# A change to a kernel

A Trainium2 kernel in raw Bass. Each change is traced through the code before it is run; then its result is given, and at the end why.

## The inputs

From the reference program:

~~~python
kernel_name = 'mk_perceiver_d2_seqx_r8_5c90c6'
~~~

The reference program's inputs, by name, type and shape:

~~~text
x: float32 [64, 32, 128]
ctx_1024: float32 [64, 257, 128]
mask_Bx1x1xS2_ff0: float32 [64, 1, 1, 257]
L0_xattn_Wq: float32 [128, 128]
L0_xattn_bq: float32 [128]
L0_xattn_Wk: float32 [128, 128]
L0_xattn_bk: float32 [128]
L0_xattn_Wv: float32 [128, 128]
L0_xattn_bv: float32 [128]
L0_xattn_Wo: float32 [128, 128]
L0_xattn_bo: float32 [128]
L0_attn_phazor: float32 [128, 2]
L0_attn_phazor_init: float32 [128, 2]
L0_attn_last_conv_re: float32 [128]
L0_attn_last_conv_im: float32 [128]
L0_ffn_Wg: float32 [128, 16]
L0_ffn_bg: float32 [16]
L0_ffn_W1: float32 [16, 128, 512]
L0_ffn_b1: float32 [16, 512]
L0_ffn_W2: float32 [16, 512, 128]
L0_ffn_b2: float32 [16, 128]
L1_xattn_Wq: float32 [3, 128, 128]
L1_xattn_bq: float32 [128]
L1_xattn_Wk: float32 [3, 128, 128]
L1_xattn_bk: float32 [128]
L1_xattn_Wv: float32 [3, 128, 128]
L1_xattn_bv: float32 [128]
L1_xattn_Wo: float32 [128, 128]
L1_xattn_bo: float32 [128]
L1_attn_wq: float32 [128, 128]
L1_attn_bq: float32 [128]
L1_attn_wk: float32 [128, 128]
L1_attn_bk: float32 [128]
L1_attn_wv: float32 [128, 128]
L1_attn_bv: float32 [128]
L1_attn_wo: float32 [128, 128]
L1_attn_bo: float32 [128]
L1_ffn_q_w: float32 [1024, 128]
L1_ffn_k_w: float32 [1024, 128]
L1_ffn_v_w: float32 [64, 128, 128]
L1_ffn_o_w: float32 [64, 128, 128]
L1_ffn_sel_v_w: float32 [64, 128]
L1_ffn_sel_o_w: float32 [64, 128]
L1_ffn_route_scale: float32 [1]
~~~

## The kernel

This version passes the check below. Parts that the changes do not touch are left out, as marked.

~~~python
from contextlib import ExitStack
import math
import numpy as np
import concourse.bass as bass
from concourse import mybir
ALU = mybir.AluOpType
ACT = mybir.ActivationFunctionType
F32 = mybir.dt.float32
BF16 = mybir.dt.bfloat16
F32R = mybir.dt.float32r
U32 = mybir.dt.uint32
AX_X = mybir.AxisListType.X
B = 64
L = 32
D = 128
S = 257
NH = 16
DH = D // NH
PT = 128
TPB = PT // L
NT = B // TPB
TOK = B * L
HG = 4
SF = 2
EPS = 1e-5
CONV_AHEAD = (0, 4)
ROUTE_AHEAD = (4, 6)
EXPERT_AHEAD = (6, 14)
GATHER_AHEAD = (14, 16)
NE = 16
CAP = -(-TOK // NE)
HID = 512
HC = HID // PT
EB = 4
FH = 8
FE = 8
FP = 128
CONST_PARTS = [("ident", 128), ("head16", 16), ("head4", 4), ("upto", 128), ("ones", 128), ("head32", 32), ("spread", 4 * 128),
               ("token_row", NT), ("rotate", 128), ("cos", L), ("sin", L), ("own_head", PT), ("own_group", HG * D),
               ("rank16", NE), ("rank8", FE)]
CONST_AT = {}
_at = 0
for _name, _n in CONST_PARTS:
    CONST_AT[_name] = (_at, _at + _n)
    _at += _n
CONST_COLS = _at
def shape_constants():
    c = {}
    p = np.arange(PT)
    c["ident"] = np.eye(PT)
    c["head16"] = (p[:, None] // DH == np.arange(NH)[None, :])
    c["head4"] = ((p[:, None] // DH) % HG == np.arange(HG)[None, :])
    c["upto"] = (p[:, None] <= p[None, :])
    c["ones"] = np.ones((PT, PT))
    c["head32"] = (p[:, None] // DH == np.arange(32)[None, :])
    c["spread"] = np.zeros((4, 32, 4, PT))
    for k in range(4):
        c["spread"][k, :NH, k] = (np.arange(NH)[:, None] == p[None, :] // DH)
    c["spread"] = c["spread"].reshape(PT, 4 * PT)
# ... lines 60 to 76 left out
def wait_count(eng, sem, count):
    if isinstance(count, int) and count <= 0:
        return
    eng.wait_ge(sem, count)
def live(i, j, lag, total=B, per=TPB):
    return not isinstance(i, int) or 0 <= per * i + j - lag < total
# ... lines 83 to 111 left out
def layer_norm(nc, st, tag, padded=False, products=(), first=False, loads=None, on_group=None, on_scalar=None,
               behind=None, stats_made=False):
    st.xnT = st.xnT_pad[:, :, 1:L + 1] if padded else st.xnT_flat.rearrange("p (b l) -> p b l", l=L)
    with ExitStack() as ctx:
        stats = st.stats
        w = ctx.enter_context(nc.sbuf_tensor(f"moments_{tag}", [PT, 8, NT], F32))
        sem = lambda n: st.norm_sem(f"{n}_{tag}")
        stats_done, moment_done, std_done, xn_done, turned, xnT_done, made, kept, pad_done = map(
            sem, ("stats_done", "moment_done", "std_done", "xn_done", "turned", "xnT_done", "made", "kept",
# ... lines 121 to 125 left out
        with nc.Block() as block:
# ... lines 127 to 138 left out
            def _(dve):
# ... lines 140 to 147 left out
                nc.vector.tensor_tensor(dif, stats[:, :, 1], stats[:, :, 4], ALU.subtract).then_inc(moment_done, 1)
# ... lines 149 to 159 left out
                for t in range(NT):
                    nc.vector.tensor_scalar(xn[:, t, :], x[:, t, :], mean[:, t:t + 1], rstd[:, t:t + 1],
                                            ALU.subtract, ALU.mult).then_inc(xn_done, 1)
# ... lines 163 to 217 left out
def cross_attention_over_queries(nc, st):
    psum, cst, x = st.psum, st.cst, st.x
    qT = st.qT
    with ExitStack() as ctx:
        sb = lambda n, shape, dt=F32: ctx.enter_context(nc.sbuf_tensor("a_" + n, shape, dt))
        sems = []
        def sem(n):
            sems.append(ctx.enter_context(nc.semaphore("a_" + n)))
            return sems[-1]
# ... lines 227 to 233 left out
        prob = sb("prob", [PT, 4, SF * NH, L])
        top = sb("top", [PT, 2, SF * NH])
# ... lines 236 to 248 left out
        heads = sb("heads", [PT, TPB * L])
# ... lines 250 to 264 left out
        ph_in, mag2_done, act_done, scale_done, power_done = map(sem, (
            "ph_in", "mag2_done", "act_done", "scale_done", "power_done"))
        lload, lturn, lkept, lkv, lkv_kept, lprod_done, ls_done, lsm, lsp, latt, bv_step, bias_in = map(
            sem, ("lload", "lturn", "lkept", "lkv", "lkv_kept", "lprod_done", "ls_done", "lsm", "lsp", "latt",
                  "bv_step", "bias_in"))
        lscore = psum[:, 0, :].rearrange("p (b l) -> p b l", l=L)
        with nc.Block() as block:
            @block.sync
            def _(sp):
                sp.dma_start(left_in[:], st.ctx[:, S - 1, :]).then_inc(lload, 16)
# ... lines 275 to 287 left out
            def _(pe):
                pe.wait_ge(lload, 16)
                nc.tensor.transpose(psum[:, 4, 0:B], left_in[:], cst["ident"][0:B, 0:B]).then_inc(lturn, 1)
# ... lines 291 to 295 left out
                    mm = nc.tensor.matmul(psum[32 * k:32 * (k + 1), 0, :], cst["head32"],
                                          lprod[:, LB * k:LB * (k + 1), :], start=True, stop=True,
                                          tile_position=(0, 32 * k))
# ... lines 299 to 301 left out
                    nc.tensor.matmul(psum[:, k, :], cst["spread"][:, PT * k:PT * (k + 1)], lprob[:],
                                     start=True, stop=True).then_inc(latt, 1)
            @block.vector
            def _(dve):
# ... lines 306 to 311 left out
                nc.vector.tensor_tensor(lprod[:], qT[:].rearrange("p (b l) -> p b l", l=L),
                                        klT[:].unsqueeze(2).broadcast_to([PT, B, L]), ALU.mult).then_inc(lprod_done, 1)
# ... lines 314 to 320 left out
                for k in range(3):
# ... lines 322 to 324 left out
                    nc.vector.tensor_tensor(bv_rest[:], bv_rest[:], bv_parts[:, k], ALU.subtract).then_inc(bv_step, 1)
                nc.vector.tensor_scalar(bv_sum[:, 0], bv_parts[:, 0], cst["ident"][0:3, 0:1], None, ALU.mult
                                        ).then_inc(bv_step, 1)
                dve.wait_ge(bv_step, 7)
                nc.vector.scalar_tensor_tensor(bv_sum[:, 1], bv_parts[:, 1], cst["ident"][0:3, 1:2], bv_sum[:, 0],
                                               ALU.mult, ALU.add).then_inc(bv_step, 1)
                dve.wait_ge(bv_step, 8)
                nc.vector.scalar_tensor_tensor(bv_sum[:, 0], bv_parts[:, 2], cst["ident"][0:3, 2:3], bv_sum[:, 1],
                                               ALU.mult, ALU.add).then_inc(bv_step, 1)
# ... lines 334 to 346 left out
                while m < L:
# ... lines 348 to 352 left out
                    nc.vector.scalar_tensor_tensor(re[:, m + 1:2 * m + 1], re[:, 1:m + 1], a, t1[:, 0:m],
                                                   ALU.mult, ALU.subtract).then_inc(power_done, 1)
# ... lines 355 to 370 left out
                nc.vector.tensor_tensor(lprob[:], lscore, ltop[:].unsqueeze(2).broadcast_to([PT, LB, L]),
                                        ALU.subtract).then_inc(lsm, 1)
# ... lines 373 to 377 left out
                nc.vector.tensor_tensor(lprob[:], lprob[:], linv[:].unsqueeze(2).broadcast_to([PT, LB, L]),
                                        ALU.mult).then_inc(lsp, 1)
                for k in range(4):
                    dve.wait_ge(latt, k + 1)
                    nc.vector.tensor_tensor(
                        lattn[:, 512 * k:512 * (k + 1)].rearrange("p (b l) -> p b l", l=L),
                        psum[:, k, :].rearrange("p (b l) -> p b l", l=L),
                        vlT[:, 16 * k:16 * (k + 1)].unsqueeze(2).broadcast_to([PT, 16, L]), ALU.mult)
            @block.scalar
            def _(act):
                act.wait_ge(mag2_done, 4)
                nc.scalar.activation(w[:, 3:4], w[:, 2:3], ACT.Sqrt).then_inc(act_done, 1)
                act.wait_ge(act_done, 1)
                nc.scalar.activation(w[:, 4:5], w[:, 3:4], ACT.Exp, scale=-1.0).then_inc(act_done, 1)
                act.wait_ge(lsm, 2)
                nc.scalar.activation(lprob[:], lprob[:], ACT.Exp).then_inc(lsm, 1)
        load_done = [sem(f"load_done{k}") for k in range(4)]
        store_done = [sem(f"store_done{k}") for k in range(4)]
        (turned, left_put, ctxT_kept, kT_kept, v_done, v_kept, qbd_done, s_done, top_done, sub_done, exp_done,
         total_done, inv_done, vz_done, pv_done, attn_kept, pairs_done, heads_done, summed_done, o_done, x_done) = map(sem, (
             "turned", "left_put", "ctxT_kept", "kT_kept", "v_done", "v_kept", "qbd_done", "s_done",
             "top_done", "sub_done", "exp_done", "total_done", "inv_done", "vz_done", "pv_done", "attn_kept",
             "pairs_done", "heads_done", "summed_done", "o_done", "x_done"))
        scores = [psum[:, 0:2, :].rearrange("p t (h l) -> p (t h) l", l=L),
                  psum[:, 2:4, :].rearrange("p t (h l) -> p (t h) l", l=L)]
        T_BANK, KV_BANK, O_BANK, A_BANK = 4, 5, 6, 7
        V_AT = SF * PT
        KV, SC, PV, OUT = 1, 2, 4, 2
        with nc.Block() as block:
            @block.sync
            def _(sp):
                def step(i):
                    for j in range(TPB):
                        n = TPB * i + j
                        if live(i, j, 0):
                            wait_count(sp, turned, n - 3)
                            sp.dma_start(ctx_in[:, j, :, :], st.ctx[n, 0:SF * PT, :].rearrange(
                                "(t p) d -> p t d", p=PT)).then_inc(load_done[j], 16)
                tile_steps(sp, step, 1, 0)
            @block.gpsimd
            def _(pool):
                def step(i):
                    for j in range(TPB):
                        if live(i, j, 0):
                            n = TPB * i + j
                            wait_count(pool, v_done, n - 3)
                            wait_count(pool, store_done[j], 16 * i)
                            nc.gpsimd.tensor_copy(ctxT[:, j, S:S + 1], leftT[:, bass.ds(n, 1)]).then_inc(left_put, 1)
                        if live(i, j, KV):
                            n = TPB * i + j - KV
                            wait_count(pool, s_done, n - 1)
                            nc.gpsimd.tensor_tensor(
                                qbd[:, (j - KV) % 2], qT[:, bass.ds(n * L, L)].unsqueeze(1).broadcast_to([PT, NH, L]),
                                cst["head16"].unsqueeze(2).broadcast_to([PT, NH, L]), ALU.mult).then_inc(qbd_done, 1)
                        if live(i, j, PV):
                            n = TPB * i + j - PV
                            pool.wait_ge(inv_done, n + 1)
                            pool.wait_ge(v_kept, n + 1)
                            wait_count(pool, pv_done, n - 1)
                            nc.gpsimd.tensor_tensor(
                                vz[:, (j - PV) % 2].rearrange("p (h d) -> p h d", d=DH),
                                v[:, (j - PV) % 4].rearrange("p (h d) -> p h d", d=DH),
                                inv[:, (j - PV) % 2].unsqueeze(2).broadcast_to([PT, SF * NH, DH]),
                                ALU.mult).then_inc(vz_done, 1)
                        if j == 0 and live_tile(i, OUT):
                            pool.wait_ge(attn_kept, i - OUT + 1)
# ... lines 444 to 446 left out
                        if j == 1 and live_tile(i, OUT):
                            pool.wait_ge(pairs_done, i - OUT + 1)
                            nc.gpsimd.tensor_tensor(heads[:], pairs[:, 0], pairs[:, 1], ALU.add
# ... lines 450 to 452 left out
                            nc.gpsimd.tensor_tensor(summed[:], heads[:], lattn[:, bass.ds((i - OUT) * PT, PT)],
# ... lines 454 to 456 left out
            def _(pe):
                def step(i):
                    for j in range(TPB):
                        n = TPB * i + j
                        if live(i, j, 0):
                            pe.wait_ge(load_done[j], 16 * (i + 1))
                            wait_count(pe, ctxT_kept, n)
                            for t in range(SF):
                                mm = nc.tensor.transpose(psum[:, T_BANK, PT * t:PT * (t + 1)], ctx_in[:, j, t, :],
                                                         st.ident)
                            mm.then_inc(turned, 1)
                        if live(i, j, SC):
                            m = n - SC
                            pe.wait_ge(kT_kept, m + 1)
                            pe.wait_ge(qbd_done, m + 1)
                            wait_count(pe, sub_done, m - 1)
                            for t in range(SF):
                                mm = nc.tensor.matmul(psum[:, 2 * ((j - SC) % 2) + t, :],
                                                      kT[:, (j - SC) % 2, PT * t:PT * (t + 1)],
                                                      qbd[:, (j - SC) % 2], start=True, stop=True)
                            mm.then_inc(s_done, 1)
                        if live(i, j, KV):
                            m = n - KV
                            c = (j - KV) % 4
                            pe.wait_ge(ctxT_kept, m + 1)
                            wait_count(pe, v_kept, m)
                            nc.tensor.matmul(psum[:, KV_BANK, 0:SF * PT], wk, ctxT[:, c, 1:SF * PT + 1],
                                             start=True, stop=True)
                            nc.tensor.matmul(psum[:, KV_BANK, V_AT:V_AT + SF * D], ones3[:],
                                             bv3[:].rearrange("p t d -> p (t d)"), start=True, stop=False)
                            for t in range(SF):
                                mm = nc.tensor.matmul(psum[:, KV_BANK, V_AT + D * t:V_AT + D * (t + 1)],
                                                      ctxT[:, c, 1 + PT * t:1 + PT * (t + 1)], wv,
                                                      start=False, stop=(t == SF - 1))
                            mm.then_inc(v_done, 1)
                        if live(i, j, PV):
                            m = n - PV
                            c = (j - PV) % 4
                            pe.wait_ge(vz_done, m + 1)
                            if c == 0:
                                wait_count(pe, attn_kept, i - 1)
                            for t in range(SF):
                                for g in range(HG):
                                    mm = nc.tensor.matmul(
# ... lines 501 to 503 left out
                                        start=(t == 0), stop=(t == SF - 1), tile_position=(0, 32 * g))
                            mm.then_inc(pv_done, 1)
                        if j == 2 and live_tile(i, OUT):
# ... lines 507 to 511 left out
                            nc.tensor.matmul(o, cst["ones"][0:1, :], st.row["L0_xattn_bo"], start=False, stop=True
                                             ).then_inc(o_done, 1)
                tile_steps(pe, step)
            @block.vector
            def _(dve):
                def step(i):
                    for j in range(TPB):
                        n = TPB * i + j
                        if j == 3 and live_tile(i, OUT):
                            dve.wait_ge(o_done, i - OUT + 1)
                            xt = x[:, bass.ds(i - OUT, 1), :].rearrange("p o d -> p (o d)")
                            nc.vector.tensor_tensor(xt, xt, psum[:, O_BANK, 0:D], ALU.add).then_inc(x_done, 1)
                        if live(i, j, SC):
                            m = n - SC
                            sc = scores[(j - SC) % 2]
                            dve.wait_ge(s_done, m + 1)
                            nc.vector.tensor_reduce(top[:, (j - SC) % 2], sc, AX_X, ALU.max).then_inc(top_done, 1)
                        if live(i, j, SC + 1):
                            m = n - SC - 1
                            c = (j - SC - 1) % 4
                            dve.wait_ge(exp_done, m + 1)
                            nc.vector.tensor_reduce(total[:, c % 2], prob[:, c], AX_X, ALU.add).then_inc(total_done, 1)
                        if live(i, j, SC):
                            m = n - SC
                            c = (j - SC) % 4
                            dve.wait_ge(top_done, m + 1)
                            wait_count(dve, pv_done, m - 3)
                            nc.vector.tensor_tensor(prob[:, c], scores[c % 2],
                                                    top[:, c % 2].unsqueeze(2).broadcast_to([PT, SF * NH, L]),
                                                    ALU.subtract).then_inc(sub_done, 1)
                        if live(i, j, SC + 1):
                            m = n - SC - 1
                            c = (j - SC - 1) % 2
                            dve.wait_ge(total_done, m + 1)
                            wait_count(dve, vz_done, m - 1)
                            nc.vector.reciprocal(inv[:, c], total[:, c]).then_inc(inv_done, 1)
                tile_steps(dve, step)
            @block.scalar
            def _(act):
                nc.scalar.preload_act_table(ACT.Exp)
                def step(i):
                    for j in range(TPB):
                        n = TPB * i + j
                        if live(i, j, 0):
                            act.wait_ge(turned, n + 1)
                            wait_count(act, v_done, n - 3)
                            wait_count(act, store_done[j], 16 * i)
                            nc.scalar.activation(ctxT[:, j, 1:SF * PT + 1], psum[:, T_BANK, 0:SF * PT], ACT.Copy
                                                 ).then_inc(ctxT_kept, 1)
                        if live(i, j, KV):
                            m = n - KV
                            act.wait_ge(left_put, m + 1)
                            act.wait_ge(ctxT_kept, m + 1)
                            act.dma_start(st.ctx_all[:, bass.ds(m, 1), :].rearrange("p o s -> p (o s)"),
                                          ctxT[:, (j - KV) % 4, :]).then_inc(store_done[(j - KV) % 4], 16)
                            act.wait_ge(v_done, m + 1)
                            wait_count(act, s_done, m - 1)
                            nc.scalar.activation(kT[:, (j - KV) % 2], psum[:, KV_BANK, 0:SF * PT], ACT.Identity,
                                                 bias=bk).then_inc(kT_kept, 1)
                            wait_count(act, vz_done, m - 3)
                            nc.scalar.activation(v[:, (j - KV) % 4], psum[:, KV_BANK, V_AT:V_AT + SF * D], ACT.Copy
                                                 ).then_inc(v_kept, 1)
                        if j == 3 and live_tile(i, 1):
                            t = i - 1
                            act.wait_ge(pv_done, TPB * (t + 1))
                            wait_count(act, pairs_done, t)
                            for h in range(HG):
                                ins = nc.scalar.activation(attn[:, h], psum[:, A_BANK, :].rearrange(
                                    "p (b h l) -> p b h l", b=TPB, h=HG)[:, :, h, :], ACT.Copy,
                                    scale=cst["head4"][:, h:h + 1])
                            ins.then_inc(attn_kept, 1)
                        if live(i, j, SC):
                            m = n - SC
                            act.wait_ge(sub_done, m + 1)
                            nc.scalar.activation(prob[:, (j - SC) % 4], prob[:, (j - SC) % 4], ACT.Exp
                                                 ).then_inc(exp_done, 1)
                tile_steps(act, step)
                for k in range(4):
                    act.wait_ge(store_done[k], 16 * NT)
        clear_counts(nc, sems)
class ContextProjection:
    BANKS = 4
    GROUPS = B // 4
    def __init__(self, nc, st, ctx):
        self.nc, self.st = nc, st
        sb = lambda n, shape: ctx.enter_context(nc.sbuf_tensor("p_" + n, shape, F32))
        self.sems = []
        def sem(n):
            self.sems.append(ctx.enter_context(nc.semaphore("p_" + n)))
            return self.sems[-1]
        self.ctxT = sb("ctxT", [PT, 4, S + 2])
        self.v = sb("v", [PT, 4, SF * D])
        self.load_done = [sem(f"load_done{k}") for k in range(4)]
        self.store_done = [sem(f"store_done{k}") for k in range(4)]
        self.v_done, self.k_done, self.v_kept, self.k_kept = map(sem, ("v_done", "k_done", "v_kept", "k_kept"))
    def load(self, sp, g, j):
        n = 4 * g + j
        wait_count(sp, self.k_done, n - 3)
        sp.dma_start(self.ctxT[:, j, :], self.st.ctx_all[:, bass.ds(n, 1), :].rearrange("p o s -> p (o s)")
                     ).then_inc(self.load_done[j], 16)
    def project(self, pe, g, j):
        nc, st, n = self.nc, self.st, 4 * g + j
        bank = self.BANKS + 2 * (j % 2)
        pe.wait_ge(self.load_done[j], 16 * (g + 1))
        wait_count(pe, self.v_kept, n - 1)
# ... lines 617 to 621 left out
        mm.then_inc(self.v_done, 1)
# ... lines 623 to 627 left out
    def keep(self, act, g, j):
        nc, st, n = self.nc, self.st, 4 * g + j
        bank = self.BANKS + 2 * (j % 2)
        act.wait_ge(self.v_done, n + 1)
        wait_count(act, self.store_done[j], 16 * g)
        nc.scalar.activation(self.v[:, j, :], st.psum[:, bank, 0:SF * D], ACT.Copy).then_inc(self.v_kept, 1)
# ... lines 634 to 637 left out
        act.wait_ge(self.v_kept, n + 1)
# ... lines 639 to 654 left out
def long_convolution(nc, st, ahead):
    x, psum = st.x, st.psum
    with ExitStack() as ctx:
        sb = lambda n, shape, dt=F32: ctx.enter_context(nc.sbuf_tensor("b_" + n, shape, dt))
        sems = []
        def sem(n):
            sems.append(ctx.enter_context(nc.semaphore("b_" + n)))
            return sems[-1]
        filt, past = st.filt, st.past
        y = sb("y", [PT, B, L])
        tap_done, turned, x_done = map(sem, ("tap_done", "turned", "x_done"))
        with nc.Block() as block:
# ... lines 667 to 673 left out
            def _(dve):
# ... lines 675 to 681 left out
                for k in range(4):
                    dve.wait_ge(turned, k + 1)
# ... lines 684 to 689 left out
            def _(pe):
                ahead.run(pe, ahead.project, CONV_AHEAD)
                pe.wait_ge(tap_done, L)
                for k in range(4):
# ... lines 694 to 697 left out
                    mm.then_inc(turned, 1)
        clear_counts(nc, sems)
def routed_ffn(nc, st, ahead, once):
    x, xn, psum, cst = st.x, st.xn, st.psum, st.cst
    with ExitStack() as ctx:
        sb = lambda n, shape, dt=F32: ctx.enter_context(nc.sbuf_tensor("c_" + n, shape, dt))
        sems = []
        def sem(n):
            sems.append(ctx.enter_context(nc.semaphore("c_" + n)))
            return sems[-1]
# ... lines 708 to 715 left out
        before = sb("before", [PT, 2, NT, NE])
# ... lines 717 to 727 left out
        top, total, gate, first, count, keep, slot, gk, dstf, srcf = (r[:, k, :] for k in range(10))
# ... lines 729 to 748 left out
                nc.tensor.transpose(psum[:, 2, 0:NE * HC], b1[:], cst["ident"][0:NE * HC, 0:NE * HC]
                                    ).then_inc(b1_turned, 1)
# ... lines 751 to 754 left out
                nc.tensor.matmul(psum[:, 1, 0:NT * NE], cst["upto"], onehot[:], start=True, stop=False)
                nc.tensor.matmul(psum[:, 1, 0:NT * NE], cst["ones"], before[:, 0], start=False, stop=True
                                 ).then_inc(count_done, 1)
# ... lines 758 to 835 left out
        turned, rowsT_kept, h_done, hT_kept, y_done, y_kept, updated = map(sem, (
# ... lines 837 to 842 left out
        with nc.Block() as block:
# ... lines 844 to 903 left out
                            nc.tensor.matmul(psum[:, 3, 0:D], cst["ones"][0:1, :], b2[:, c, :],
                                             start=False, stop=True).then_inc(y_done, 1)
# ... lines 906 to 925 left out
            def _(pool):
                def step(i):
                    for j in range(EB):
                        if is_live(i, j, YL):
                            m, c = EB * i + j - YL, (j - YL) % EB
                            pool.wait_ge(y_kept, m + 1)
                            pool.dma_start(answers[bass.ds(m * CAP, CAP), :], y[:, c, :]).then_inc(y_stored[c], 16)
# ... lines 933 to 971 left out
class ConvAttentionOnce:
    def __init__(self, nc, st, ctx):
        self.nc, self.st = nc, st
        self.mask_dram = nc.dram_tensor("mask_dram", (B, S), F32).ap()
        self.vleft_dram = nc.dram_tensor("vleft_dram", (B, HG, D), F32).ap()
        kept = lambda n, shape, dt=F32: ctx.enter_context(nc.sbuf_tensor("d_" + n, shape, dt))
# ... lines 978 to 983 left out
        self.mask = sb("mask", [B, S])
# ... lines 985 to 989 left out
    def load(self, sp):
        sp.dma_start(self.last_in[:], self.st.ctx[:, S - 2:S, :]).then_inc(self.pre_in, 16)
        sp.dma_start(self.mask[:], self.st.dram["mask_Bx1x1xS2_ff0"].rearrange("b o u s -> (b o u) s")
                     ).then_inc(self.pre_in, 16)
    def store(self, sp):
        sp.wait_ge(self.mask_scaled, 1)
        sp.dma_start(self.mask_dram, self.mask[:]).then_inc(self.mask_stored, 16)
# ... lines 997 to 1002 left out
        nc, st, psum = self.nc, self.st, self.st.psum
        pe.wait_ge(self.pre_in, 32)
        for r in range(2):
            mm = nc.tensor.transpose(psum[:, 0, B * r:B * (r + 1)], self.last_in[:, r, :], st.cst["ident"][0:B, 0:B])
# ... lines 1007 to 1013 left out
    def vector(self, dve):
        nc, st, psum, cst = self.nc, self.st, self.st.psum, self.st.cst
        dve.wait_ge(self.pre_in, 32)
        nc.vector.tensor_scalar(self.mask[:], self.mask[:], -1e9, None, ALU.mult).then_inc(self.mask_scaled, 1)
# ... lines 1018 to 1025 left out
def conv_cross_attention(nc, st, once):
    psum, cst, x, qT = st.psum, st.cst, st.x, st.qT
    with ExitStack() as ctx:
        sb = lambda n, shape, dt=F32: ctx.enter_context(nc.sbuf_tensor("d_" + n, shape, dt))
        sems = []
        def sem(n):
            sems.append(ctx.enter_context(nc.semaphore("d_" + n)))
            return sems[-1]
        out_bias, wo = once.out_bias, st.w["L1_xattn_Wo"]
        HALF = HG // 2
        vl = sb("vl", [HG, 4, D])
        mask = sb("mask_rows", [PT, 4, S])
        v = sb("v", [PT, 4, SF * D])
        qbd = sb("qbd", [PT, 2, NH, L])
        prob = sb("prob", [PT, 2, HG, S])
# ... lines 1041 to 1043 left out
        invrep = sb("invrep", [PT, 2, HG, 32])
        pT = sb("pT", [PT, 2, 2, HALF, SF, PT])
        plT = sb("plT", [HG, 2, PT])
        scale = sb("scale", [PT, 2, PT])
        attn = sb("attn", [PT, HG, TPB, L])
        pairs = sb("pairs", [PT, 2, TPB * L])
        heads = sb("heads", [PT, TPB * L])
        load_done = [sem(f"load_done{k}") for k in range(4)]
        (qbd_done, inv_done, invrep_done, turned_l, plT_kept, pv_done, scale_kept, attn_done, pairs_done, heads_done,
         o_done, x_done, x_seen) = map(sem, ("qbd_done", "inv_done", "invrep_done", "turned_l", "plT_kept", "pv_done", "scale_kept",
                       "attn_done", "pairs_done", "heads_done", "o_done", "x_done", "x_seen"))
        s_done, masked_done, ntop_done, exp_done, turned, pT_kept = (
            [sem(f"{n}{a}") for a in range(2)] for n in ("s_done", "masked_done", "ntop_done", "exp_done", "turned", "pT_kept"))
        T_BANK, A_BANK, O_BANK = 4, 6, 7
        LEFT_AT = PT
        TL, PV, NORM = 1, 2, 3
        steps = lambda eng, step: tile_steps(eng, step, 2, 1)
        with nc.Block() as block:
            @block.sync
            def _(sp):
                def step(i):
                    for j in range(TPB):
                        n = TPB * i + j
                        if live(i, j, 0):
                            wait_count(sp, pv_done, n - 3)
                            sp.dma_start(v[:, j, :], st.v_dram[n]).then_inc(load_done[j], 16)
                            sp.dma_start(vl[:, j, :], once.vleft_dram[n]).then_inc(load_done[j], 16)
                            sp.dma_start(mask[:, j, :], once.mask_dram[bass.ds(n, 1), :].broadcast_to([PT, S])).then_inc(load_done[j], 16)
                steps(sp, step)
            @block.gpsimd
            def _(pool):
                def step(i):
                    for j in range(TPB):
                        n = TPB * i + j
                        if live(i, j, 0):
                            wait_count(pool, s_done[1], n - 1)
                            nc.gpsimd.tensor_tensor(
                                qbd[:, j % 2], qT[:, bass.ds(n * L, L)].unsqueeze(1).broadcast_to([PT, NH, L]),
                                cst["head16"].unsqueeze(2).broadcast_to([PT, NH, L]), ALU.mult).then_inc(qbd_done, 1)
                        if live(i, j, PV):
                            m, c = n - PV, (j - PV) % 2
                            pool.wait_ge(inv_done, m + 1)
                            wait_count(pool, pv_done, m - 1)
                            nc.gpsimd.tensor_tensor(invrep[:, c], inv[:, c].unsqueeze(2).broadcast_to([PT, HG, 32]),
# ... lines 1088 to 1091 left out
            def _(pe):
                def step(i):
                    for j in range(TPB):
                        n = TPB * i + j
                        if live(i, j, 0):
                            pe.wait_ge(load_done[j], 48 * (i + 1))
                            pe.wait_ge(qbd_done, n + 1)
                            keys = st.ctx_all[:, bass.ds(n, 1), 0:S].rearrange("p o s -> p (o s)")
                            for a in range(2):
                                wait_count(pe, masked_done[a], n)
# ... lines 1102 to 1105 left out
                                mm.then_inc(s_done[a], 1)
                        if j == 3 and live_tile(i, 1):
                            t = i - 1
                            pe.wait_ge(heads_done, t + 1)
                            wait_count(pe, plT_kept, n - TL if live(i, j, TL) else B)
                            o = psum[:, O_BANK, 0:D]
                            nc.tensor.matmul(o, heads[:], wo, start=True, stop=False)
                            nc.tensor.matmul(o, cst["ones"][0:1, :], out_bias[:], start=False, stop=True
                                             ).then_inc(o_done, 1)
                        if live(i, j, TL):
                            m, c = n - TL, (j - TL) % 2
                            for a in range(2):
                                pe.wait_ge(exp_done[a], m + 1)
                                wait_count(pe, pT_kept[a], m)
# ... lines 1120 to 1125 left out
                                mm.then_inc(turned[a], 1)
                        if live(i, j, PV):
                            m, c = n - PV, (j - PV) % 2
                            at = psum[:, A_BANK, 256 * c:256 * c + PT]
                            for a in range(2):
                                pe.wait_ge(pT_kept[a], m + 1)
# ... lines 1132 to 1144 left out
                            nc.tensor.matmul(psum[:, A_BANK, 256 * c + PT:256 * (c + 1)],
                                             invrep[:, c].rearrange("p g r -> p (g r)"), st.ident,
                                             start=True, stop=True).then_inc(pv_done, 1)
                        if live(i, j, TL):
# ... lines 1149 to 1152 left out
                            nc.tensor.transpose(psum[0:HG, O_BANK, LEFT_AT:LEFT_AT + PT], prob[:, c, :, S - 1],
                                                st.ident).then_inc(turned_l, 1)
                steps(pe, step)
            @block.vector
            def _(dve):
                def step(i):
                    for j in range(TPB):
                        n = TPB * i + j
                        for a in range(2):
                            if live(i, j, 0):
                                if a == 0:
                                    dve.wait_ge(load_done[j], 48 * (i + 1))
                                    wait_count(dve, turned_l, n - 1)
                                half = slice(HALF * a, HALF * (a + 1))
                                dve.wait_ge(s_done[a], n + 1)
                                nc.vector.tensor_tensor(prob[:, j % 2, half], psum[:, half, 0:S], mask[
                                    :, j, :].unsqueeze(1).broadcast_to([PT, HALF, S]), ALU.add
                                    ).then_inc(masked_done[a], 1)
                                dve.wait_ge(masked_done[a], n + 1)
                                wait_count(dve, exp_done[a], n - 1)
                                nc.vector.tensor_reduce(ntop[:, j % 2, half], prob[:, j % 2, half], AX_X, ALU.max,
                                                        negate=True).then_inc(ntop_done[a], 1)
# ... lines 1175 to 1201 left out
                        if live(i, j, TL):
                            m, c = n - TL, (j - TL) % 2
                            for a in range(2):
                                dve.wait_ge(exp_done[a], m + 1)
# ... lines 1206 to 1251 left out
        self.nc, self.st, self.raw, self.to, self.out_bias, self.sin_part = nc, st, raw, (q, k), out_bias, sin_part
# ... lines 1253 to 1277 left out
        nc, st = self.nc, self.st
# ... lines 1279 to 1286 left out
        nc, st = self.nc, self.st
# ... lines 1288 to 1299 left out
def rope_self_attention(nc, st):
    psum, cst, x = st.psum, st.cst, st.x
    q, rk = st.qT, st.xn_flat
    with ExitStack() as ctx:
        sb = lambda n, shape, dt=F32: ctx.enter_context(nc.sbuf_tensor("e_" + n, shape, dt))
        sems = []
        def sem(n):
            sems.append(ctx.enter_context(nc.semaphore("e_" + n)))
            return sems[-1]
# ... lines 1309 to 1319 left out
        prob = sb("prob", [PT, 2, NH, L])
        pT = sb("pT", [PT, 2, NH * L])
        top = sb("top", [PT, NH])
# ... lines 1323 to 1326 left out
        heads = sb("heads", [PT, TPB * L])
# ... lines 1328 to 1333 left out
        SC, NORM, PV, OUT = 1, 2, 3, 4
        is_live = lambda i, j, lag: live(i, j, lag, NT, 2)
        steps = lambda eng, step: tile_steps(eng, step, 2, 2, NT // 2)
        with nc.Block() as block:
# ... lines 1338 to 1389 left out
                            nc.tensor.matmul(o, cst["ones"][0:1, :], out_bias[:], start=False, stop=True
                                             ).then_inc(o_done, 1)
                steps(pe, step)
            @block.vector
            def _(dve):
                over_k = lambda a: a.unsqueeze(2).broadcast_to([PT, NH, L])
                def step(i):
                    for j in range(2):
                        n = 2 * i + j
                        if is_live(i, j, SC):
                            m, c = n - SC, (j - SC) % 2
                            sc = psum[:, c, :].rearrange("p (h k) -> p h k", k=L)
                            dve.wait_ge(s_done, m + 1)
                            nc.vector.tensor_reduce(top[:], sc, AX_X, ALU.max).then_inc(top_done, 1)
                            dve.wait_ge(top_done, m + 1)
                            nc.vector.tensor_tensor(prob[:, c], sc, over_k(top[:]), ALU.subtract).then_inc(sub_done, 1)
                        if is_live(i, j, OUT):
                            m = n - OUT
                            dve.wait_ge(attn_kept, m + 1)
# ... lines 1409 to 1415 left out
                        if is_live(i, j, NORM):
                            m, c = n - NORM, (j - NORM) % 2
                            dve.wait_ge(exp_done, m + 1)
                            nc.vector.tensor_reduce(total[:], prob[:, c], AX_X, ALU.add).then_inc(total_done, 1)
                            dve.wait_ge(total_done, m + 1)
                            nc.vector.reciprocal(inv[:], total[:]).then_inc(inv_done, 1)
                            dve.wait_ge(inv_done, m + 1)
# ... lines 1423 to 1425 left out
                            wait_count(dve, pv_done, m - 1)
# ... lines 1427 to 1436 left out
            def _(act):
                nc.scalar.preload_act_table(ACT.Exp)
                def step(i):
                    for j in range(2):
                        n = 2 * i + j
                        if is_live(i, j, 0):
                            wait_count(act, v_done, n - 1)
                            nc.scalar.activation(xs[:, j], st.xnT_flat[:, bass.ds(n * PT, PT)], ACT.Copy
                                                 ).then_inc(xs_kept, 1)
                            wait_count(act, s_done, n - 1)
                            nc.scalar.activation(qs[:, j], q[:, bass.ds(n * PT, PT)], ACT.Copy).then_inc(qs_kept, 1)
                        if is_live(i, j, SC):
                            m, c = n - SC, (j - SC) % 2
                            act.wait_ge(sub_done, m + 1)
                            nc.scalar.activation(prob[:, c], prob[:, c], ACT.Exp).then_inc(exp_done, 1)
                            act.wait_ge(v_done, m + 1)
                            wait_count(act, pv_done, m - 1)
                            nc.scalar.activation(v[:, c], psum[:, V_BANK, 0:D], ACT.Copy).then_inc(v_kept, 1)
                        if is_live(i, j, PV):
                            m = n - PV
                            act.wait_ge(pv_done, m + 1)
# ... lines 1458 to 1461 left out
                            ins.then_inc(attn_kept, 1)
                steps(act, step)
        clear_counts(nc, sems)
def switch_head_ffn(nc, st):
    psum, cst, x = st.psum, st.cst, st.x
    with ExitStack() as ctx:
        sb = lambda n, shape, dt=F32: ctx.enter_context(nc.sbuf_tensor("f_" + n, shape, dt))
        sems = []
        def sem(n):
            sems.append(ctx.enter_context(nc.semaphore("f_" + n)))
            return sems[-1]
# ... lines 1473 to 1482 left out
        w_in = sem("w_in")
        chunk_in = [sem(f"chunk_in{k}") for k in range(2)]
        hi_done, lo_done = sem("hi_done"), sem("lo_done")
# ... lines 1486 to 1490 left out
        logits_done = sem("logits_done")
# ... lines 1492 to 1514 left out
        top = sb("top", [PT, FH])
        total = sb("total", [PT, FH])
        inv = sb("inv", [PT, FH])
        scaled = sb("scaled", [PT, 2, FE, FP])
        half = st.spare_consts[:, 0:4 * FP].rearrange("p (k d) -> p k d", k=4)
        v = st.spare_consts[:, 4 * FP:8 * FP].rearrange("p (k d) -> p k d", k=4)
        prob = st.spare_consts[:, 8 * FP:8 * FP + FH * L].rearrange("p (h l) -> p h l", l=L)
        cT_hi = sb("cT_hi", [PT, 2, PT], F32R)
        cT_lo = sb("cT_lo", [PT, 2, PT], F32R)
        acc = sb("acc", [PT, 4, D])
        pair = sb("pair", [PT, 2, D])
        choice = sel[:].rearrange("p (a e) -> p a e", e=FE)
        RH = 2 * FH
        prob_of, picked = (st.spare_consts[:, 8 * FP + FH * L + RH * FE * k:8 * FP + FH * L + RH * FE * (k + 1)].rearrange(
            "p (a e) -> p a e", e=FE) for k in range(2))
        cand = sb("cand", [PT, RH, FE])
        best = sb("best", [PT, 2, RH])
        first = sb("first", [PT, RH])
        weight = sb("weight", [PT, RH])
        GATE_STEPS = 19
        GATE_PARTS = {0: (0,), 2: (1,), 3: (2,), 5: (3,), 6: (4,), 7: (5,)}
        gate_step = sem("gate_step")
        (zeroed, xs_kept, qk_done, qk_kept, s_done, top_done, sub_done, exp_done, total_done,
         inv_done, norm_done, pT_done, pbd_done, v_done, v_scaled, v_half, v_quarter, v_kept, c_done, c_kept, xs_lo_kept, c_lo_kept,
         o_done, o_weighed, pair_done, x_done) = map(sem, (
             "zeroed", "xs_kept", "qk_done", "qk_kept", "s_done", "top_done", "sub_done",
             "exp_done", "total_done", "inv_done", "norm_done", "pT_done", "pbd_done", "v_done", "v_scaled", "v_half",
             "v_quarter", "v_kept", "c_done", "c_kept", "xs_lo_kept", "c_lo_kept", "o_done", "o_weighed", "pair_done", "x_done"))
        V_BANK, O_BANK, QK_BANK, C_BANK = 0, 2, 4, 6
        S_BANK = (5, 7)
        SC, XL, VL, CL, OL = 1, 3, 8, 12, 13
        def multiply_split(out, hi, lo, chunk, f):
            cols = slice(4 * D * f, 4 * D * (f + 1))
# ... lines 1548 to 1552 left out
        is_live = lambda i, k, lag: live(i, k, lag, TOTAL, PER)
        steps = lambda eng, step: tile_steps(eng, step, 1, 1, NT // 2)
        with nc.Block() as block:
            @block.sync
            def _(sp):
# ... lines 1558 to 1560 left out
                with sp.Fori(0, NT) as t:
                    sp.wait_ge(x_done, t + 1)
                    sp.dma_start(st.out[bass.ds(TPB * t, TPB)].rearrange("b l d -> (b l) d"),
                                 x[:, bass.ds(t, 1), :].rearrange("p o d -> p (o d)")).then_inc(st.stored, 16)
                sp.wait_ge(st.stored, 16 * NT)
            @block.tensor
            def _(pe):
                def step(i):
                    for k in range(PER):
                        s = PER * i + k
                        if is_live(i, k, CL):
# ... lines 1572 to 1575 left out
                            pe.wait_ge(v_kept, n + 1)
# ... lines 1577 to 1579 left out
                        if is_live(i, k, VL):
# ... lines 1581 to 1586 left out
                            for f in range(2):
                                wait_count(pe, v_scaled, 2 * n + f - 1)
                                multiply_split(psum[:, V_BANK + f, :], xs_hi[:, par], xs_lo[:, par], h, f
                                               ).then_inc(v_done, 1)
# ... lines 1591 to 1600 left out
                        if is_live(i, k, SC):
# ... lines 1602 to 1605 left out
                            if h == 0:
                                wait_count(pe, sub_done, 2 * i + (k - SC) // FH - 1)
# ... lines 1608 to 1611 left out
                            mm.then_inc(s_done, 1)
                        if is_live(i, k, OL):
# ... lines 1614 to 1618 left out
                            for f in range(2):
                                wait_count(pe, o_weighed, FE * (n - 1) + 4 * (f + 1))
# ... lines 1621 to 1624 left out
            def _(act):
                nc.scalar.preload_act_table(ACT.Exp)
                def step(i):
                    for k in range(PER):
# ... lines 1629 to 1635 left out
                        if is_live(i, k, VL):
# ... lines 1637 to 1641 left out
                            for f in range(2):
                                act.wait_ge(v_done, 2 * n + f + 1)
# ... lines 1644 to 1648 left out
                        if is_live(i, k, 0):
                            act.wait_ge(qk_done, s + 1)
                            wait_count(act, s_done, s - 1)
                            nc.scalar.activation(qk[:, k % 2].rearrange("p a t -> p (a t)"),
                                                 psum[:, QK_BANK, 0:2 * PT], ACT.Copy).then_inc(qk_kept, 1)
                        if k % FH == 1 and is_live(i, k, FH + 1):
                            t = 2 * i + (k - FH - 1) // FH
                            act.wait_ge(sub_done, t + 1)
                            nc.scalar.activation(prob, prob, ACT.Exp, scale=SCALE).then_inc(exp_done, 1)
# ... lines 1658 to 1833 left out
def perceiver(nc, ins, out):
    with ExitStack() as ctx:
        sb = lambda n, shape, dt=F32: ctx.enter_context(nc.sbuf_tensor(n, shape, dt))
        st = State()
        st.dram = ins
        st.ctx = ins["ctx_1024"]
        st.v_dram = nc.dram_tensor("v_dram", (B, PT, SF * D), F32).ap()
        st.x = sb("x", [PT, NT, D])
        st.xn = sb("xn", [PT, NT, D])
        st.xn_flat = st.xn[:].rearrange("p t d -> p (t d)")
        st.xnT_pad = sb("xnT", [PT, B, L + 2])
        st.xnT_flat = st.xnT_pad[:].rearrange("p b l -> p (b l)")[:, 0:TOK]
        st.qT = sb("qT", [PT, TOK])
        st.wg = sb("wg", [PT, NE])
        st.bg = sb("bg", [PT, NE])
        st.b1 = sb("b1", [NE * HC, PT])
        st.sel = sb("sel", [PT, 2 * FH * FE])
        st.rs = sb("rs", [PT, 1])
        st.stats = sb("stats", [PT, NT, 6])
        st.filt = sb("filt", [PT, L])
        st.past = sb("past", [PT, L])
        st.psum = ctx.enter_context(nc.psum_tensor("psum", [PT, 8, 512], F32))
        consts = sb("consts", [PT, CONST_COLS])
        st.cst = {n: consts[:, a:b] for n, (a, b) in CONST_AT.items()}
        st.ident = st.cst["ident"]
        st.spare_consts = consts[:, CONST_AT["upto"][0]:CONST_AT["own_group"][1]]
        wall = sb("wall", [PT, len(WEIGHTS), D])
        st.w = {n: wall[:, k, :] for k, n in enumerate(WEIGHTS)}
        cols = sb("cols", [PT, len(COLUMNS)])
        st.col = {n: cols[:, k:k + 1] for k, n in enumerate(COLUMNS)}
        rows = sb("rows", [1, len(ROWS), D])
        st.row = {n: rows[:, k, :] for k, n in enumerate(ROWS)}
        st.convw = sb("convw", [PT, 3, 3, D])
        st.spare_weights = [wall[:].rearrange("p k d -> p (k d)"), st.convw[:].rearrange("p a t d -> p (a t d)")]
        st.norm_sem = lambda n: ctx.enter_context(nc.semaphore(n))
        st.scattered = ctx.enter_context(nc.semaphore("scattered"))
        st.gathered = [ctx.enter_context(nc.semaphore(f"gathered{k}")) for k in range(2)]
        st.y_stored = [ctx.enter_context(nc.semaphore(f"y_stored{k}")) for k in range(EB)]
        st.weights_in = ctx.enter_context(nc.semaphore("weights_in"))
        st.x_in = [ctx.enter_context(nc.semaphore(f"x_in{k}")) for k in range(2)]
        st.out, st.stored = out, ctx.enter_context(nc.semaphore("stored"))
        st.weights_count = 16 * 10
# ... lines 1876 to 1895 left out
        st.load_on_sync, st.load_on_scalar = load_on_sync, load_on_scalar
        with ExitStack() as inner:
# ... lines 1898 to 1902 left out
            once = ConvAttentionOnce(nc, st, inner)
# ... lines 1904 to 1948 left out
~~~

## The check

Each version is built for the chip and then run in the instruction-level simulator with its race detector on. The run must end, and the outputs must be finite and agree with the reference within bounds. A version can fail by a data race, a semaphore race, a deadlock, NaN or inf, wrong values, a read of memory that it has not written, or a refusal by the build. The simulator fills memory that was never written with NaN and refuses most reads of bytes that still belong to an earlier tile.

## Change 1, to the kernel above

~~~diff
--- before.py
+++ after.py
@@ -393,14 +393,18 @@
                 nc.scalar.activation(lprob[:], lprob[:], ACT.Exp).then_inc(lsm, 1)
         load_done = [sem(f"load_done{k}") for k in range(4)]
         store_done = [sem(f"store_done{k}") for k in range(4)]
-        (turned, left_put, ctxT_kept, kT_kept, v_done, v_kept, qbd_done, s_done, top_done, sub_done, exp_done,
+        (turned, left_put, ctxT_kept, kT_kept, v_done, v_kept, qbd_done, s_done, top_done, sub_done, sub1_done, exp_done,
          total_done, inv_done, vz_done, pv_done, attn_kept, pairs_done, heads_done, summed_done, o_done, x_done) = map(sem, (
              "turned", "left_put", "ctxT_kept", "kT_kept", "v_done", "v_kept", "qbd_done", "s_done",
-             "top_done", "sub_done", "exp_done", "total_done", "inv_done", "vz_done", "pv_done", "attn_kept",
+             "top_done", "sub_done", "sub1_done", "exp_done", "total_done", "inv_done", "vz_done", "pv_done", "attn_kept",
              "pairs_done", "heads_done", "summed_done", "o_done", "x_done"))
         scores = [psum[:, 0:2, :].rearrange("p t (h l) -> p (t h) l", l=L),
                   psum[:, 2:4, :].rearrange("p t (h l) -> p (t h) l", l=L)]
         T_BANK, KV_BANK, O_BANK, A_BANK = 4, 5, 6, 7
+        def less_top(engine, c, t):
+            heads = slice(NH * t, NH * (t + 1))
+            return engine.tensor_tensor(prob[:, c, heads], scores[c % 2][:, heads],
+                                        top[:, c % 2, heads].unsqueeze(2).broadcast_to([PT, NH, L]), ALU.subtract)
         V_AT = SF * PT
         KV, SC, PV, OUT = 1, 2, 4, 2
         with nc.Block() as block:
@@ -429,6 +433,11 @@
                             nc.gpsimd.tensor_tensor(
                                 qbd[:, (j - KV) % 2], qT[:, bass.ds(n * L, L)].unsqueeze(1).broadcast_to([PT, NH, L]),
                                 cst["head16"].unsqueeze(2).broadcast_to([PT, NH, L]), ALU.mult).then_inc(qbd_done, 1)
+                        if live(i, j, SC):
+                            n = TPB * i + j - SC
+                            pool.wait_ge(top_done, n + 1)
+                            wait_count(pool, pv_done, n - 3)
+                            less_top(nc.gpsimd, (j - SC) % 4, 1).then_inc(sub1_done, 1)
                         if live(i, j, PV):
                             n = TPB * i + j - PV
                             pool.wait_ge(inv_done, n + 1)
@@ -470,6 +479,7 @@
                             pe.wait_ge(kT_kept, m + 1)
                             pe.wait_ge(qbd_done, m + 1)
                             wait_count(pe, sub_done, m - 1)
+                            wait_count(pe, sub1_done, m - 1)
                             for t in range(SF):
                                 mm = nc.tensor.matmul(psum[:, 2 * ((j - SC) % 2) + t, :],
                                                       kT[:, (j - SC) % 2, PT * t:PT * (t + 1)],
@@ -525,6 +535,7 @@
                             m = n - SC
                             sc = scores[(j - SC) % 2]
                             dve.wait_ge(s_done, m + 1)
+                            wait_count(dve, sub1_done, m - 1)
                             nc.vector.tensor_reduce(top[:, (j - SC) % 2], sc, AX_X, ALU.max).then_inc(top_done, 1)
                         if live(i, j, SC + 1):
                             m = n - SC - 1
@@ -536,9 +547,7 @@
                             c = (j - SC) % 4
                             dve.wait_ge(top_done, m + 1)
                             wait_count(dve, pv_done, m - 3)
-                            nc.vector.tensor_tensor(prob[:, c], scores[c % 2],
-                                                    top[:, c % 2].unsqueeze(2).broadcast_to([PT, SF * NH, L]),
-                                                    ALU.subtract).then_inc(sub_done, 1)
+                            less_top(nc.vector, c, 0).then_inc(sub_done, 1)
                         if live(i, j, SC + 1):
                             m = n - SC - 1
                             c = (j - SC - 1) % 2
@@ -583,6 +592,7 @@
                         if live(i, j, SC):
                             m = n - SC
                             act.wait_ge(sub_done, m + 1)
+                            act.wait_ge(sub1_done, m + 1)
                             nc.scalar.activation(prob[:, (j - SC) % 4], prob[:, (j - SC) % 4], ACT.Exp
                                                  ).then_inc(exp_done, 1)
                 tile_steps(act, step)
~~~

### Trace

1. Hunks in the diff's order.
 - Names: semaphore `sub1_done` is added to both the target tuple and the name tuple. A helper `less_top(engine, c, t)` is added; it touches `prob[:, c, heads]`, `scores[c % 2][:, heads]` and `top[:, c % 2, heads]`.
 - Pool: a block under `live(i, j, SC)` waits on `top_done` and `pv_done`, then runs `less_top(nc.gpsimd, (j - SC) % 4, 1)` and increments `sub1_done`.
 - PE: the score matmuls gain `wait_count(pe, sub1_done, m - 1)`.
 - Vector, maximum: gains `wait_count(dve, sub1_done, m - 1)`.
 - Vector, subtraction: the whole-width `tensor_tensor` becomes `less_top(nc.vector, c, 0)`, half the width.
 - Scalar: the Exp gains `act.wait_ge(sub1_done, m + 1)`.

2. Names and counts. The target tuple's first line now reads turned, left_put, ctxT_kept, kT_kept, v_done, v_kept, qbd_done, s_done, top_done, sub_done, sub1_done, exp_done: 12 names. The second has total_done, inv_done, vz_done, pv_done, attn_kept, pairs_done, heads_done, summed_done, o_done, x_done: 10, so 22 in all. The string tuple has 8 on its first line, 8 on its second ("top_done", "sub_done", "sub1_done", "exp_done", "total_done", "inv_done", "vz_done", "pv_done", "attn_kept" makes 9 there, correcting the 8), and 5 on its third: 8 + 9 + 5 = 22. The order agrees, `sub1_done` eleventh in both. `sem` appends to `sems`, and `clear_counts(nc, sems)` takes the new one as well.

3. Shapes in `less_top`. `NH = 16`, so t = 0 gives heads 0:16 and t = 1 gives 16:32. `prob` is `[PT, 4, SF * NH, L]` = [128, 4, 32, 32]; `prob[:, c, heads]` is [128, 16, 32]. `scores[c % 2]` is two banks viewed as [128, 32, 32], since 2 x 512 = 32 x 32; heads 0:16 cover 512 columns, one whole bank. `top[:, c % 2, heads]` is [128, 16], broadcast to [128, 16, 32]. The three shapes match. For c even, t = 0 is bank 0 and t = 1 is bank 1; for c odd, banks 2 and 3.

4. Operand legality on vector. `less_top(nc.vector, c, 0)` reads one PSUM tensor (`scores`) and one SBUF tensor (`top`), and writes SBUF `prob`. One PSUM input on the Vector engine is allowed, and the old instruction had the same kinds of operand. Legal.

5. Operand legality on Pool. In `less_top(nc.gpsimd, (j - SC) % 4, 1)` the first input is `scores[c % 2][:, 16:32]`. `scores` is written in the printed code as `psum[:, 0:2, :].rearrange(...)` and `psum[:, 2:4, :].rearrange(...)`, and `psum` is `st.psum`, which is `nc.psum_tensor("psum", [PT, 8, 512], F32)`. A rearranged view stays in PSUM. Hence the Pool instruction has a PSUM operand. Question: can the Pool engine read PSUM by any route? The Trainium skill's page "PSUM — Partial Sum Buffer" says that GpSimd has no PSUM read or write port and that any GpSimd operation with a PSUM operand fails the compiler back end's verifier. Does a condition keep this instruction from being emitted? `SC = 2`, and `live(i, j, SC)` with integer i = 0, j = 2 gives 0 <= 4*0 + 2 - 2 = 0 < 64, true; with a register i it is always true. The instruction is built for m = 0, 1, and so on through 63. Nothing sends it to another engine: `less_top` calls `engine.tensor_tensor` on the engine handed in, which is `nc.gpsimd` itself. The suspicion holds, at build time.

6. Comparison with the other Pool work in the same block, to check that the finding is not also true of the passing version. `qbd` multiply: `qT` and `cst["head16"]`, SBUF. `vz` multiply: `v`, `inv`, SBUF. The `leftT` copy: a name whose definition is not printed, but the source of a copy to `ctxT`. `heads[:]` from `pairs`; `summed` from `heads` and `lattn`: all copied to SBUF first by scalar or vector. In the printed Pool instructions there is no `psum` operand; scalar empties the bank into `attn` before Pool is given it (`attn_kept`). The new instruction is the first one that names PSUM on Pool.

7. Ordering, as if the read were legal. m = 0: PE writes banks 0 and 1, `s_done` 1; vector waits `s_done >= 1`, reduces, `top_done` 1; Pool waits `top_done >= 1`, and vector waits the same. Vector then reads bank 0 and Pool bank 1, different banks. m = 2: PE waits `sub_done >= 1` and `sub1_done >= 1` before it overwrites banks 0 and 1, so both reads of m = 0 are finished. At m = 63 the waits are 62 for each, covering m = 61, the previous user of that pair of banks. Closed by `wait_count(pe, sub1_done, m - 1)`.

8. Rewrites of `top` and `prob`. `top` has two slots: the reduce for m = 2 rewrites slot 0, which Pool reads for m = 0; `wait_count(dve, sub1_done, 1)` orders it. `prob` has four slots: Pool's write for m = 4 into slot 0 waits `pv_done >= 1`, which is PE's completion of the product for m = 0; the total's read of `prob` for m = 0 is earlier through `total_done`, `inv_done` and `vz_done` to `pv_done`. Exp waits both `sub_done` and `sub1_done` at m + 1, so neither half is unwritten.

9. A cycle? Pool at trip i, j = 2 waits `top_done >= m + 1`. Vector's reduce for m needs `s_done >= m + 1` and `sub1_done >= m - 1`, which is Pool's work two items back. PE's score for m needs `kT_kept` and `qbd_done >= m + 1`. Pool issues `qbd` for n with lag KV = 1, at step m + 1, a step before its subtraction of m at step m + 2. So `qbd` m is ahead of it in Pool's own order. Pool's `qbd` for item m + 1 stands ahead of the subtraction of m and waits `s_done >= m`, an item already scored. `pv_done >= m - 3` at step m + 2 is an item whose lag-4 Pool product was issued at step m, earlier in Pool's order. Scalar's Exp for m needs Pool's subtraction m, and Pool's later `inv_done >= m - 1` (item m - 2) hangs on Exp of m - 2, done a step or more before. No cycle appears in the printed lines.

10. Weighing. The ordering, bank separation, slot reuse, shapes and names all hold on the printed lines. What remains is the Pool `tensor_tensor` with `scores[c % 2][:, heads]`, a PSUM operand, on an engine with no path to PSUM. It is certain on every schedule and is met when the kernel is built, before any simulation, so it would mask any run-time fault. The forecast is that the build refuses the kernel.

Verdict before the run: the build refuses it (chance of passing: 2 in 100).

### Result

The version was refused by the build.

~~~text
ValueError: I-399 (InstTensorTensor): ins[0], tensor 'psum', is in PSUM, which the Pool engine (nc.gpsimd) cannot read or write, and the compiler refuses it. Issue this instruction on nc.vector or nc.scalar, or give it a tensor in SBUF
  line 464, in _: tile_steps(pool, step)
  line 87, in tile_steps: step(i)
  line 440, in step: less_top(nc.gpsimd, (j - SC) % 4, 1).then_inc(sub1_done, 1)
  line 406, in less_top: return engine.tensor_tensor(prob[:, c, heads], scores[c % 2][:, heads],
~~~

## Trying a fix

Step 5 found it: `ins[0]`, tensor 'psum', is `scores[c % 2][:, heads]`, handed to `nc.gpsimd` at line 440 through `less_top` at line 406. Pool needs that half in SBUF; Scalar can copy it into `prob`, leaving the subtraction on Pool.

~~~diff
--- before.py
+++ after.py
@@ -402,7 +402,9 @@
                   psum[:, 2:4, :].rearrange("p t (h l) -> p (t h) l", l=L)]
         T_BANK, KV_BANK, O_BANK, A_BANK = 4, 5, 6, 7
+        high_kept = sem("high_kept")
         def less_top(engine, c, t):
             heads = slice(NH * t, NH * (t + 1))
-            return engine.tensor_tensor(prob[:, c, heads], scores[c % 2][:, heads],
+            source = scores[c % 2][:, heads] if t == 0 else prob[:, c, heads]
+            return engine.tensor_tensor(prob[:, c, heads], source,
                                         top[:, c % 2, heads].unsqueeze(2).broadcast_to([PT, NH, L]), ALU.subtract)
         V_AT = SF * PT
@@ -437,5 +439,5 @@
                             n = TPB * i + j - SC
                             pool.wait_ge(top_done, n + 1)
-                            wait_count(pool, pv_done, n - 3)
+                            pool.wait_ge(high_kept, n + 1)
                             less_top(nc.gpsimd, (j - SC) % 4, 1).then_inc(sub1_done, 1)
                         if live(i, j, PV):
@@ -581,4 +583,11 @@
                             nc.scalar.activation(v[:, (j - KV) % 4], psum[:, KV_BANK, V_AT:V_AT + SF * D], ACT.Copy
                                                  ).then_inc(v_kept, 1)
+                        if live(i, j, SC):
+                            m = n - SC
+                            c = (j - SC) % 4
+                            act.wait_ge(top_done, m + 1)
+                            wait_count(act, pv_done, m - 3)
+                            nc.scalar.activation(prob[:, c, NH:SF * NH], scores[c % 2][:, NH:SF * NH], ACT.Copy
+                                                 ).then_inc(high_kept, 1)
                         if j == 3 and live_tile(i, 1):
                             t = i - 1
~~~

Pool now touches only SBUF. The copy waits `top_done`, so Vector has left that bank, and `pv_done`, so the slot is free; `sub1_done` still holds PE back. The new risk is a cycle: Pool's `vz` stands behind its subtraction, and Scalar's `attn` copy waits `pv_done`. Placing the new copy before that wait avoids it. One added semaphore is a small remaining risk, as is any left-out wait. Chance of passing: 88 in 100.

The patched version passed the check.

The run confirms that the patched version builds and passes in the simulator; it was not run on a chip. The patch cures the fault: Pool still does half of the subtraction, now from `prob` in SBUF. It gives up the direct start after `top_done`, since Pool's half now waits for an added Scalar copy. Pool's kept `top_done` wait is implied by `high_kept`. The placement before the `attn` copy was not tested alone.

## Why change 1 failed

The deciding rule comes from the message and from the Trainium skill's PSUM page: Pool can neither read nor write PSUM. Rearranging or slicing a view does not move it to SBUF, so the instruction is refused as it is emitted, before any wait counts. Before the change, the whole-width subtraction was issued on `nc.vector`, which may take one PSUM input, and that protected these lines.

On a chip. The build refuses this version, so no program exists and nothing reaches a chip.

The trace in hindsight. The forecast was right. Step 5 decided it, following `scores` back to `psum` and finding that `engine` is `nc.gpsimd` itself. One clause of step 6 is too wide: the printed line has Pool itself write `heads`, so not all of those operands were put in SBUF by scalar or vector.

Step 6 leans partly on left-out lines: the full `pairs` and `summed` instructions and the definitions of `lattn`, `pairs`, `v` and `inv` are not printed. Steps 7 to 9, on ordering, slot reuse and cycles, were not run for the direct PSUM read, because the build stopped first. The patched version ran clean with the split kept, but it adds the Scalar copy and `high_kept`, so its pass does not test those steps as written.

To carry over. When any instruction is put on `nc.gpsimd`, follow every operand through its rearranged views and helper arguments back to its allocation, and check that none is a PSUM tensor before looking at waits.
